# A change to a kernel

A Trainium2 kernel in raw Bass. Each change is traced through the code before it is run; then its result is given, and at the end why.

## The kernel

This version passes the check below. Parts that the changes do not touch are left out, as marked.

~~~python
from collections import deque, namedtuple
from contextlib import ExitStack
import numpy as np
import concourse.bass as bass
from concourse import mybir
F32 = mybir.dt.float32
F32R = mybir.dt.float32r
ALU = mybir.AluOpType
ACT = mybir.ActivationFunctionType
AX = mybir.AxisListType
P = 128
SEQS, TOK, DIM = 8, 128, 256
KC = DIM // P
ALL = SEQS * TOK
HALF = ALL // 2
EPS = 1e-5
HEADS, DK, SLOTS = 16, 128, 64
PAIRS = HEADS // 2
# ... lines 19 to 21 left out
QUAD = 32
C_TRI, C_TRIS, C_ID, C_COS, C_SIN, C_ONE, C_FREQ, C_BEFORE, C_LOW_W, C_LOW_U = 0, 128, 256, 384, 512, 640, 641, 645, 709, 710
C_ALL = C_LOW_U + 1
# ... lines 25 to 42 left out
FILLS = [("QK", 0), ("SN", 0), ("ST", 0), ("QK", 1), ("SN", 1), ("QK", 2), ("QK", 3), ("VG", 0), ("QK", 4),
    ("QK", 5), ("VG", 1), ("VG", 2), ("QK", 6), ("VG", 3), ("ST", 1), ("VG", 4), ("VG", 5), ("QK", 7), ("VG", 6),
    ("VG", 7), ("CS", 0), ("CS", 1)]
NFILL = len(FILLS)
NDRAIN = NFILL - 2
PLACE = {f: n for n, f in enumerate(FILLS)}
# ... lines 49 to 54 stand in the diff
        return 4 * (PAIRS - 2) + LAST_ORDER.index((i, g))
    return 4 * i + g
def at(i, g, back=0):
# ... lines 58 to 69 left out
COUNTS = {"QK": 8, "ST": 2, "SN": 2, "VG": 8, "CS": 2}
PE_ORDER = [("A", 0), ("QK", 0), ("A", 1), ("E", 0), ("SN", 0), ("ST", 0), ("A", 2), ("E", 1), ("QK", 1), ("E", 2),
    ("T", 0), ("A", 3), ("W", 0), ("SN", 1), ("QK", 2), ("T", 1), ("QK", 3), ("O", 0), ("E", 3), ("VG", 0),
# ... lines 73 to 83 stand in the diff
    ("OT", 3), ("VG", 6), ("VG", 7), ("CS", 0), ("CS", 1)]
POOL_ORDER = [("QK", 0), ("VGLO", 0), ("E", 0), ("E", 1), ("WO", 0), ("QK", 1), ("E", 2), ("QK", 2), ("SUM", 0),
    ("MS", 0), ("E", 3), ("QK", 3), ("SN", 0), ("SUM", 1), ("MS", 1), ("QK", 4), ("WOLO", 0), ("SUM", 2),
    ("SUM", 3), ("MS", 2), ("QK", 5), ("MS", 3), ("SN", 1), ("QK", 6), ("QK", 7), ("QKLO", 0)]
H_PE = [("U", 0, -1), ("TURN", 1, -1), ("QK", 0, -1), ("QK", 1, -1), ("U", 1, -1), ("VG", 0, -1), ("VG", 1, -1),
    ("VG", 2, -1), ("VG", 3, -1), ("VG", 4, -1), ("QK", 2, -1), ("SN", 0, -1), ("SN", 1, -1), ("QK", 3, -1),
    ("VG", 5, -1), ("ST", 0, -1), ("ST", 1, -1), ("VG", 6, -1), ("QK", 4, -1), ("QK", 5, -1), ("QK", 6, -1),
    ("A", 0, 0), ("QK", 7, -1), ("VG", 7, -1), ("E", 0, 0), ("CS", 0, -1), ("A", 1, 0), ("QK", 0, 0), ("SN", 0, 0),
    ("A", 2, 0), ("E", 1, 0), ("ST", 0, 0), ("T", 0, 0), ("QK", 1, 0), ("E", 2, 0), ("CS", 1, -1), ("A", 3, 0),
    ("W", 0, 0), ("SN", 1, 0), ("T", 1, 0), ("QK", 2, 0), ("E", 3, 0), ("QK", 3, 0), ("O", 0, 0), ("W", 1, 0),
    ("T", 2, 0), ("VG", 0, 0), ("QK", 4, 0), ("O", 1, 0), ("W", 2, 0), ("T", 3, 0), ("QK", 5, 0), ("OT", 0, 0),
# ... lines 95 to 118 stand in the diff
    ("SUM", 2, 0), ("MS", 0, 0), ("E", 3, 0), ("QK", 3, 0), ("MS", 1, 0), ("QK", 4, 0), ("MS", 2, 0), ("SUM", 3, 0),
    ("QK", 5, 0), ("QK", 6, 0), ("MS", 3, 0), ("SN", 0, 0), ("SN", 1, 0), ("QKLO", 0, 0), ("QK", 7, 0)]
PROJECTING = {"QK", "VG", "ST", "SN", "CS", "W2P", "VGHI", "VGLO", "QKHI", "QKLO"}
# ... lines 122 to 130 left out
    return any(step in ("6VG", "U", "GT") for step, n in names[names.index(("6CS", 0)):names.index(("6CS", 1))])
def shared_banks():
    before, last = {}, {"E": ("Y", 3, PAIRS - 3), "T": ("OT", 3, PAIRS - 3)}
    for step, n, b in X_PE_START:
        if step in LAST_TWO and LAST_TWO[step][0] in ("E", "Y", "T", "OT"):
# ... lines 136 to 141 left out
def head_plan():
    plan, last = {}, dict.fromkeys(range(8))
    for step, n, i in head_steps(H_PE):
        if step in FILLING:
            place = len(plan)
            number = place % 8 if place < SPREAD else place % 2
# ... lines 148 to 152 left out
def every_turn(engine, head, run, banks, extra=(), before=lambda step, n, i: None):
    plan = head_plan()
    for step, n, i in head_steps(head):
        before(step, n, i)
        if step in dict(extra):
# ... lines 158 to 162 left out
        run(i, attend=True)
    def last_two(step, n, i, ps=None):
        run(i, attend=True, only=[(step, n)], given=ps)
# ... lines 166 to 172 left out
class Norm:
    def __init__(self, nc, ctx, banks, xs, hn, ht_hi, ht_lo, ident, name):
        sb = lambda n, s: ctx.enter_context(nc.sbuf_tensor(f"{name}_{n}", s, F32))
        sem = lambda n: ctx.enter_context(nc.semaphore(f"{name}_{n}"))
        self.banks, self.xs, self.hn, self.ht_hi, self.ht_lo, self.ident = banks, xs, hn, ht_hi, ht_lo, ident
# ... lines 178 to 186 left out
    def vector_variance(self, dve, half):
# ... lines 188 to 191 left out
        dve.wait_ge(self.mv_done, 4 * half + 4)
        dve.tensor_scalar(self.var_eps[:, seqs, 0], self.mv[:, seqs, 1], EPS, None, ALU.add).then_inc(self.var_done, 1)
    def vector_norm(self, dve, half):
        dve.wait_ge(self.rstd_done, half + 1)
        for b in range(4 * half, 4 * half + 4):
            dve.tensor_scalar(self.hn[:, b, :], self.xs[:, b, :], self.mv[:, b, 0:1], self.rstd[:, b, 0:1],
                              ALU.subtract, ALU.mult).then_inc(self.hn_done, 1)
    def pool(self, pool):
        pool.memset(self.minus_half[:, :], -0.5).then_inc(self.half_set, 1)
        pool.wait_ge(self.half_set, 1)
        for half in range(2):
            seqs = slice(4 * half, 4 * half + 4)
            pool.wait_ge(self.var_done, half + 1)
            pool.tensor_tensor(self.rstd[:, seqs, 0], self.var_eps[:, seqs, 0], self.minus_half[:, seqs], ALU.pow).then_inc(self.rstd_done, 1)
    def tensor(self, pe, half, between=lambda half: None):
        for b in range(4):
            pe.wait_ge(self.hn_done, 4 * half + b + 1)
# ... lines 209 to 215 left out
    def scalar(self, act, half):
        for n in range(2 * half, 2 * half + 2):
            kc = n % 2
            act.wait_ge(self.turned, n + 1)
            act.activation(self.ht_hi[:, kc, half * HALF:(half + 1) * HALF], self.banks[n][:, :], ACT.Copy).then_inc(self.hi_done, 1)
    def vector_low(self, dve, half):
        for n in range(2 * half, 2 * half + 2):
            kc = n % 2
            cols = slice(half * HALF, (half + 1) * HALF)
            dve.wait_ge(self.hi_done, n + 1)
            dve.tensor_tensor(self.ht_lo[:, kc, cols], self.banks[n][:, :], self.ht_hi[:, kc, cols].bitcast(F32),
                              ALU.subtract).then_inc(self.lo_done, 1)
# ... lines 228 to 230 left out
class Rotary:
    def __init__(self, nc, ctx, con):
        sb = lambda n, s: ctx.enter_context(nc.sbuf_tensor(f"rotary_{n}", s, F32))
        sem = lambda n: ctx.enter_context(nc.semaphore(f"rotary_{n}"))
        self.con, self.pos = con, sb("pos", [P, SEQS, 2])
# ... lines 236 to 238 left out
    def vector_angles(self, dve):
# ... lines 240 to 242 left out
        for c in range(SEQS):
            dve.tensor_tensor(angle[:, 0, c, :].rearrange("p (a f) -> p a f", a=2), pos[:, c, :].unsqueeze(2).to_broadcast([P, 2, 2]),
                              freq, ALU.mult).then_inc(table, 1)
        n = SEQS
        dve.wait_ge(table, n)
        dve.tensor_scalar(angle[:, 1, :, :], angle[:, 0, :, :], np.pi / 2, None, ALU.add).then_inc(table, 1)
        dve.wait_ge(table, n + 1)
        dve.tensor_scalar(turns_[:, :, :, :], angle[:, :, :, :], 1 / TWO_PI, ROUNDER, ALU.mult, ALU.add).then_inc(table, 1)
        dve.wait_ge(table, n + 2)
        dve.tensor_scalar(turns_[:, :, :, :], turns_[:, :, :, :], ROUNDER, None, ALU.subtract).then_inc(table, 1)
        dve.wait_ge(table, n + 3)
        dve.scalar_tensor_tensor(out=angle[:, :, :, :], in0=turns_[:, :, :, :], scalar=-TWO_PI_HI, in1=angle[:, :, :, :],
                                 op0=ALU.mult, op1=ALU.add).then_inc(table, 1)
        dve.wait_ge(table, n + 4)
        dve.scalar_tensor_tensor(out=angle[:, :, :, :], in0=turns_[:, :, :, :], scalar=-(TWO_PI - TWO_PI_HI), in1=angle[:, :, :, :],
                                 op0=ALU.mult, op1=ALU.add).then_inc(table, 1)
# ... lines 259 to 263 left out
    def vector_tables(self, dve):
        cos, sin, trig = self.cos, self.sin, self.trig
        dve.wait_ge(self.trig_done, 1)
        for c in range(2):
            dve.tensor_copy(cos[:, :, :, c], trig[:, 1, :, :]).then_inc(self.tables_done, 1)
            dve.tensor_scalar(sin[:, :, :, c], trig[:, 0, :, :], 2.0 * c - 1.0, None, ALU.mult).then_inc(self.tables_done, 1)
        dve.wait_ge(self.tables_done, 4)
SlotAttention = namedtuple("SlotAttention", "sync tensor vector scalar gpsimd projections_done late_done wait_drained done_with finished places")
def slot_attention(nc, ctx, banks, xs, hn, ht_hi, ht_lo, con, rotary, early, x_in, a):
    tri, tris = con[:, C_TRI:C_TRI + TOK], con[:, C_TRIS:C_TRIS + TOK]
    ident, cos, sin = con[:, C_ID:C_ID + P], con[:, C_COS:C_COS + TOK], con[:, C_SIN:C_SIN + TOK]
    def sb(name, shape, dt=F32):
        return ctx.enter_context(nc.sbuf_tensor("sa_" + name, shape, dt))
    def sem(name):
        return ctx.enter_context(nc.semaphore("sa_" + name))
# ... lines 279 to 285 stand in the diff
    log_cs = sb("log_cs", [P, 2, HALF])
    places["late"] = nc.sbuf_base
    vg_hi, vg_lo = sb("vg_hi", [P, KC, 512], F32R), sb("vg_lo", [P, KC, 512], F32R)
    qk_hi, qk_lo = sb("qk_hi", [P, KC, 512], F32R), sb("qk_lo", [P, KC, 512], F32R)
    rope_cos, rope_sin = sb("rope_cos", [P, 2, HALF]), sb("rope_sin", [P, 2, HALF])
# ... lines 291 to 293 left out
    places["rest"] = nc.sbuf_base
    v, gate = sb("v", [P, SEQS, 2 * DK]), sb("gate", [P, SEQS, 2 * DK])
# ... lines 296 to 302 stand in the diff
    blank = junk[:, 0, :]
    wo_raw, wo = sb("wo_raw", [P, 2, DIM]), sb("wo", [P, 2, DIM])
# ... lines 305 to 308 left out
    ss, msq, rms = sb("ss", [P, 2, 4]), sb("msq", [P, 2, 4]), sb("rms", [P, 2, 4])
    minus_half, stats2, var2 = sb("minus_half", [P, 4]), sb("stats2", [P, SEQS, 6]), sb("var2", [P, SEQS])
# ... lines 311 to 319 stand in the diff
    fill, drain, summed = sem("fill"), sem("drain"), sem("summed")
    fill_apart = {n: sem("fill_" + n) for n in COUNTS}
    drain_apart = {n: sem("drain_" + n) for n in COUNTS if n != "CS"}
    def qk_split(r):
        return r + QUARTERS
    def wait_filled(engine, r, f):
        if apart(r, f):
            engine.wait_ge(fill_apart[f[0]], count_apart(r, f))
        else:
            engine.wait_ge(fill, filled(r, f))
# ... lines 330 to 348 left out
    def sync(sp):
# ... lines 350 to 358 left out
        sp.dma_start(con[:, C_COS:C_ALL], a["constants"][:, C_COS:C_ALL]).then_inc(con_in, 16)
        sp.dma_start(vg_raw[:, :, :], a["wvg"][0]).then_inc(vg_in, 16)
        sp.dma_start(ws2_raw[:, :, :], a["ws2"]).then_inc(ws2_in, 16)
        sp.dma_start(con[:, 0:C_ID], a["constants"][:, 0:C_ID]).then_inc(tri_in, 16)
# ... lines 363 to 378 left out
        sp.wait_ge(wo_scaled, PAIRS)
        sp.dma_start(wo_raw[:, :, :], a["wo"][PAIRS - 1]).then_inc(wo_in, 16)
    def tensor(pe):
# ... lines 382 to 387 left out
        def slot_inputs(half):
            pe.wait_ge(ws1_lo_done, 1)
            pe.wait_ge(norm.hi_done, 2 * half + 2)
            pe.wait_ge(norm.lo_done, 2 * half + 2)
            cols = slice(half * HALF, (half + 1) * HALF)
            for kc in range(KC):
                mm = split_product(pe, banks[4 + half][:, :], ws1_hi[:, kc, :], ws1_lo[:, kc, :],
                                   ht_hi[:, kc, cols], ht_lo[:, kc, cols], kc == 0, kc == KC - 1)
            mm.then_inc(u_ready, 1)
# ... lines 397 to 400 left out
        norm.tensor(pe, 0, between=lambda half: keep_clocked(1))
# ... lines 402 to 407 left out
        def run(i, attend, only=(), given=None):
            r = i + 1
            for step, n in only or turns(PE_ORDER, i):
# ... lines 411 to 504 left out
                elif step == "QK":
                    c, j = n // 4, n % 4
                    if not attend:
                        pe.wait_ge(norm.lo_done, 2 * c + 2)
# ... lines 509 to 512 left out
                    cols, w = slice(c * HALF, (c + 1) * HALF), slice(j * DK, (j + 1) * DK)
# ... lines 514 to 517 left out
                elif step == "VG":
                    if not attend:
                        pe.wait_ge(norm.lo_done, 2 * (n // 4) + 2)
                    if n == 0:
                        pe.wait_ge(vg_lo_done, r + 1)
                    cols = slice(n * TOK, (n + 1) * TOK)
                    for kc in range(KC):
                        mm = split_product(pe, ps[:, :], ht_hi[:, kc, cols], ht_lo[:, kc, cols],
                                           vg_hi[:, kc, :], vg_lo[:, kc, :], kc == 0, kc == KC - 1)
# ... lines 527 to 539 stand in the diff
                                       ws2_pair[:, :], start=True, stop=True)
                    mm.then_inc(filling, 1)
                elif step == "CS":
                    if not attend:
# ... lines 544 to 548 left out
        def head_waits(step, n, i):
            if step in FILLING:
                number, previous = plan[step, n, i]
# ... lines 552 to 558 stand in the diff
                wait_drained(pe, *last_fill(number))
        return every_turn(pe, H_PE, run, banks, {"TURN": lambda n: norm.tensor(pe, n), "U": slot_inputs}, before=head_waits)
    def vector(dve):
# ... lines 562 to 568 left out
        norm.vector_stats(dve, x_in, 2)
        norm.vector_norm(dve, 0)
        norm.vector_stats(dve, x_in, 3)
        norm.vector_variance(dve, 1)
        dve.wait_ge(ws1_hi_done, 1)
# ... lines 574 to 592 stand in the diff
                g, s = n, buffer_of(i, n, 2) if step in GROUPED else n % 2
                draining = drain_apart[step] if step in FILLING and apart(r, (step, n)) else drain
                if step in FILLING:
                    ps = banks[PLACE[step, n] % 2] if given is None else given
                    wait_filled(dve, r, (step, n))
                if step == "A":
# ... lines 599 to 602 left out
                    dve.tensor_tensor(att[:, s, :, :], bank(ps_a, 0, 512, 4),
                                      tris.unsqueeze(1).to_broadcast([P, 4, TOK]), ALU.mult).then_inc(masked, 1)
                elif step == "E":
# ... lines 606 to 608 left out
                    dve.tensor_tensor(okb[:, s, :, :], bank(ps_e, 0, 256, 4),
                                      enz[:, 2 * g:2 * g + 2, :].rearrange("p b (h m) -> p (b h) m", h=2), ALU.mult).then_inc(scaled, 1)
# ... lines 611 to 629 left out
                elif step == "OT":
                    dve.wait_ge(ogt_done, at(i, g))
                    dve.wait_ge(y_ready, at(i, g, 2))
                    dve.tensor_tensor(ogt_lo[:, s, :, :], bank(ps_t, 0, 512, 4), ogt_hi[:, s, :, :].bitcast(F32),
                                      ALU.subtract).then_inc(ogt_lo_done, 1)
                elif step == "Y":
                    dve.wait_ge(y_ready, at(i, g))
                    dve.wait_ge(added, at(i, g, 1))
                    dve.tensor_tensor(xs[:, 2 * g:2 * g + 2, :], bank(ps_y, 0, 512, 2), xs[:, 2 * g:2 * g + 2, :],
                                      ALU.add).then_inc(added, 1)
                elif step == "N2":
# ... lines 641 to 647 left out
                    dve.tensor_scalar(var2[:, 2 * g:2 * g + 2], early["mv"][:, 2 * g:2 * g + 2, 1], EPS, None, ALU.add).then_inc(var2_done, 1)
                elif step == "QK":
# ... lines 650 to 656 left out
                    dve.tensor_tensor(rs[0:64], psv[64:128], sin4[64:128], ALU.mult)
                    dve.tensor_tensor(rs[64:128], psv[0:64], sin4[0:64], ALU.mult).then_inc(draining, 1)
                elif step == "VG":
                    dve.wait_ge(th_done, 8 * r + n + 1)
                    if attend:
# ... lines 662 to 667 stand in the diff
                        dve.wait_ge(done, 2 * r + n - 1)
# ... lines 669 to 675 stand in the diff
        act.sem_inc(wo_hi_done, 1)
        act.preload_act_table_set("exp_and_others")
        act.wait_ge(ws1_in, 16)
        act.activation(ws1_hi[:, :, :], ws1_raw[:, :, :], ACT.Copy).then_inc(ws1_hi_done, 1)
        norm.scalar(act, 0)
        def query_weights(j):
            w = slice(j * DK, (j + 1) * DK)
            if j == 0:
                act.wait_ge(qk_in, 16)
            act.activation(qk_hi[:, :, w], qk_raw[:, :, w], ACT.Copy).then_inc(qk_hi_done, 1)
# ... lines 686 to 694 stand in the diff
        def run(i, attend, only=(), given=None):
            r = i + 1
            for step, n in only or turns(ACT_ORDER, i):
                g, s = n, buffer_of(i, n, 2) if step in GROUPED else n % 2
                if (step, n) == ("CS", 0) or (step, n) == ("CS", 1) and isinstance(r, int) and r == PAIRS - 1 and apart_sums():
                    act.preload_act_table_set("natural_log_exp_and_others")
                if step in ("VG", "CS"):
                    ps = banks[PLACE[step, n] % 2] if given is None else given
# ... lines 703 to 713 stand in the diff
                    act.activation(vg_hi[:, :, :], vg_raw[:, :, :], ACT.Copy).then_inc(vg_hi_done, 1)
                elif step == "QKHI":
                    act.wait_ge(qk_in, 16 * r + 32)
                    wait_filled(act, r, ("QK", 7))
                    act.activation(qk_hi[:, :, :], qk_raw[:, :, :], ACT.Copy).then_inc(qk_hi_done, 1)
# ... lines 719 to 726 left out
                elif step == "T":
                    act.wait_ge(t_ready, at(i, g))
                    act.wait_ge(w_ready, at(i, g, 2))
                    act.activation(qet[:, s, :, :], bank(ps_t, 0, 256, 2), ACT.Copy).then_inc(qet_done, 1)
# ... lines 731 to 738 left out
                elif step == "OT":
                    act.wait_ge(ot_ready, at(i, g))
                    act.wait_ge(y_ready, at(i, g, 2))
                    act.activation(ogt_hi[:, s, :, :], bank(ps_t, 0, 512, 4), ACT.Copy).then_inc(ogt_done, 1)
                elif step == "WOHI":
# ... lines 744 to 746 left out
                    act.activation(wo_hi[:, wo_set(i), :, :], wo[:, :, :], ACT.Copy).then_inc(wo_hi_done, 1)
                elif step == "VG":
                    if attend:
                        act.wait_ge(o_ready, at(i, n // 2))
                    act.activation(v[:, n, :], ps[:, 0:256], ACT.Copy).then_inc(v_done, 1)
# ... lines 752 to 754 left out
                elif step == "ST":
                    wait_drained(act, r, ("ST", n))
                    if attend:
                        act.wait_ge(w_ready, at(i, 2 * n + 1))
                    cols = slice(n * HALF, (n + 1) * HALF)
                    act.activation(es_t[:, cols], st[:, n, :], ACT.Exp).then_inc(es_t_done, 1)
                elif step == "SN":
# ... lines 762 to 767 left out
                    if attend:
                        wait_filled(act, i, ("CS", n))
                    act.activation(es_hi[:, n, :].rearrange("p (b m) -> p b m", b=4), es[:, 4 * n:4 * n + 4, :],
                                   ACT.Copy).then_inc(es_hi_done, 1)
                elif step == "CS":
# ... lines 773 to 779 left out
                    act.activation(enz[:, 4 * n:4 * n + 4, :], log_cs[:, n, :].rearrange("p (b m) -> p b m", b=4),
                                   ACT.Exp, scale=-1.0).then_inc(enz_done, 1)
                    if n == 1:
# ... lines 783 to 789 stand in the diff
        pool.sem_inc(wo_scaled, 1)
        pool.sem_inc(wo_lo_done, 1)
        norm.pool(pool)
        for j in range(QUARTERS):
            w = slice(j * DK, (j + 1) * DK)
            pool.wait_ge(qk_hi_done, j + 1)
            pool.tensor_tensor(qk_lo[:, :, w], qk_raw[:, :, w], qk_hi[:, :, w].bitcast(F32), ALU.subtract).then_inc(qk_lo_done, 1)
        pool.memset(minus_half[:, :], -0.5).then_inc(half_set, 1)
        pool.wait_ge(vg_hi_done, 1)
        pool.tensor_tensor(vg_lo[:, :, :], vg_raw[:, :, :], vg_hi[:, :, :].bitcast(F32), ALU.subtract).then_inc(vg_lo_done, 1)
        pool.wait_ge(gnorm_in, 16)
        pool.tensor_scalar(half_gnorm[:, :], gnorm[:, :], 0.5 * EPS ** -0.5, None, ALU.mult).then_inc(half_set, 1)
        pool.wait_ge(half_set, 2)
        def run(i, attend, only=(), given=None):
            r = i + 1
            for step, n in only or turns(POOL_ORDER, i):
                g, s = n, buffer_of(i, n, 2) if step in GROUPED else n % 2
                if step == "QK":
# ... lines 808 to 811 left out
                    pool.tensor_tensor(dst[:, h, c * HALF:(c + 1) * HALF], rope_cos[:, s, :], rope_sin[:, s, :],
                                       ALU.add).then_inc(roped, 1)
                elif step == "E":
# ... lines 815 to 817 left out
                    pool.tensor_tensor(qe[:, s, :, :], ex[:, s, :, :],
                                       enz[:, 2 * g:2 * g + 2, :].rearrange("p b (h m) -> p (b h) m", h=2), ALU.mult).then_inc(qe_done, 1)
                elif step == "SUM":
                    pool.wait_ge(exp_done, at(i, g))
                    pool.wait_ge(msq_done, at(i, g, 4))
                    pool.tensor_tensor(total2[:, buffer_of(i, g, 4), :], total[:, buffer_of(i, g, 4), :], total[:, buffer_of(i, g, 4), :], ALU.mult).then_inc(total2_done, 1)
                elif step == "MS":
# ... lines 825 to 827 left out
                    pool.tensor_tensor(msq[:, s, :], total2[:, buffer_of(i, g, 4), :], ss[:, s, :], ALU.add).then_inc(msq_done, 1)
# ... lines 829 to 831 left out
                elif step == "SN":
                    pool.wait_ge(es_hi_done, 2 * r + n + 1)
                    if attend:
                        wait_filled(pool, i, ("CS", n))
                    pool.tensor_tensor(es_lo[:, n, :].rearrange("p (b m) -> p b m", b=4), es[:, 4 * n:4 * n + 4, :],
                                       es_hi[:, n, :].bitcast(F32).rearrange("p (b m) -> p b m", b=4), ALU.subtract).then_inc(es_lo_done, 1)
                elif step == "WO":
# ... lines 839 to 841 left out
                    pool.tensor_tensor(wo[:, :, :], wo_raw[:, :, :], half_gnorm[:, 0:1].unsqueeze(2).to_broadcast([P, 2, DIM]),
                                       ALU.mult).then_inc(wo_scaled, 1)
                elif step == "WOLO":
# ... lines 845 to 847 left out
                    pool.tensor_tensor(wo_lo[:, wo_set(i), :, :], wo[:, :, :], wo_hi[:, wo_set(i), :, :].bitcast(F32), ALU.subtract).then_inc(wo_lo_done, 1)
# ... lines 849 to 852 left out
                elif step == "VGLO":
                    pool.wait_ge(vg_hi_done, r + 1)
                    pool.tensor_tensor(vg_lo[:, :, :], vg_raw[:, :, :], vg_hi[:, :, :].bitcast(F32), ALU.subtract).then_inc(vg_lo_done, 1)
                elif step == "QKLO":
                    pool.wait_ge(qk_hi_done, qk_split(r + 1))
                    pool.tensor_tensor(qk_lo[:, :, :], qk_raw[:, :, :], qk_hi[:, :, :].bitcast(F32), ALU.subtract).then_inc(qk_lo_done, 1)
        return every_turn(pool, H_POOL, run, banks)
    def projections_done(engine):
        for f in [(step, 1) for step in ("ST", "SN", "CS")] + [(step, n - 1) for step, n in LATE.items() if n]:
            wait_filled(engine, PAIRS - 1, f)
            wait_drained(engine, PAIRS - 1, f)
        engine.wait_ge(enz_done, 2 * PAIRS)
        engine.wait_ge(es_t_done, 2 * PAIRS)
        engine.wait_ge(qk_lo_done, qk_split(PAIRS - 1))
        engine.wait_ge(vg_lo_done, PAIRS)
        engine.wait_ge(roped, 8 * (PAIRS - 1) + LATE["QK"])
    def late_done(engine):
        for step in LATE:
            wait_filled(engine, PAIRS - 1, (step, 7))
            wait_drained(engine, PAIRS - 1, (step, 7))
        engine.wait_ge(roped, 8 * PAIRS)
    done_with = {0: (summed, 2 * PAIRS - 3), 1: (summed, 2 * PAIRS - 2), 2: (masked, at(PAIRS - 1, 3)), 3: (added, at(PAIRS - 1, 3)),
                 4: (ogt_lo_done, at(PAIRS - 1, 3)), 5: (w2_done, at(PAIRS - 1, 3))}
    return SlotAttention(sync, tensor, vector, scalar, gpsimd, projections_done, late_done, wait_drained, done_with, (added, at(PAIRS - 1, 3)), places)
# ... lines 877 to 906 left out
X_PE_END = [("L2", 0, 6), ("U", 1, 5), ("U", 2, 5), ("T", 0, 5), ("L2", 1, 6), ("AV", 0, 6), ("L1", 0, 7),
# ... lines 908 to 911 left out
    ("OUT", 0, 7), ("Y", 0, 6), ("T", 2, 6), ("U", 4, 6), ("Y", 1, 6), ("T", 3, 6), ("HT", 0, 7), ("Y", 2, 6),
    ("GT", 0, 7), ("U", 1, 7), ("Y", 3, 6), ("T", 4, 6), ("U", 2, 7), ("T", 0, 7), ("U", 3, 7), ("T", 1, 7),
    ("Y", 4, 6), ("U", 4, 7), ("T", 2, 7), ("Y", 0, 7), ("Y", 1, 7), ("T", 3, 7), ("Y", 2, 7), ("T", 4, 7),
    ("Y", 3, 7), ("Y", 4, 7)]
# ... lines 916 to 935 stand in the diff
    ("R", 1, 6), ("R", 2, 6), ("DV", 0, 7), ("GT", 0, 6), ("T", 4, 5), ("U", 1, 6), ("DV", 1, 7), ("U", 2, 6),
    ("T", 0, 6), ("Y", 0, 5), ("T", 1, 6), ("OUT", 0, 7), ("S3", 0, 7), ("U", 3, 6), ("HN", 0, 7), ("T", 2, 6),
    ("HT", 0, 7), ("U", 4, 6), ("T", 3, 6), ("R", 0, 7), ("R", 1, 7), ("R", 2, 7), ("GT", 0, 7), ("T", 4, 6),
# ... lines 939 to 1005 left out
    for step, n in table:
# ... lines 1007 to 1009 left out
def bank_plan():
    free, plan = deque([(0, None), (1, None)]), {}
    for turn in TURNS:
        for step, n, b in steps_of(PE_TABLES, turn):
            if (step, n) in FREED:
                free.append((FREED[step, n], None))
            if step in FILLERS:
                for part in parts_of(step, n):
                    number, before = free.popleft()
# ... lines 1019 to 1035 left out
def cross_ffn(nc, ctx, banks, xs, hn, ht_hi, ht_lo, con, rotary, early, slots, a, out):
    ident = con[:, C_ID:C_ID + P]
    def sem(name):
        return ctx.enter_context(nc.semaphore("xf_" + name))
    places = slots.places
    sb = Placed(nc, places["projections"], places["late"])
# ... lines 1042 to 1057 left out
    sb = Placed(nc, places["late"], places["scores"])
# ... lines 1059 to 1061 left out
    sb = Placed(nc, places["scores"], places["rest"])
    wt = sb("wt", [P, 8, 4, TOK])
    sb = Placed(nc, places["rest"], places["kept"])
# ... lines 1065 to 1067 left out
    avt, att = sb("avt", [P, 2, 4, TOK]), sb("att", [P, DIM])
# ... lines 1069 to 1077 left out
        sem(n) for n in ("h2_done", "top_done", "rsum_done", "att_done", "added", "g_dve")]
    stats3_done, mv3_done, var3_done, rstd3_done, hn_done = [
        sem(n) for n in ("stats3_done", "mv3_done", "var3_done", "rstd3_done", "hn_done")]
    pe_g, pe_tt, pe_l1, pe_l2, pe_av, pe_ab, pe_at, pe_out = [
        sem(n) for n in ("pe_g", "pe_tt", "pe_l1", "pe_l2", "pe_av", "pe_ab", "pe_at", "pe_out")]
    g_act, tt_done, exp_done, v_done, hi_done, avt_done, att_t_done = [
        sem(n) for n in ("g_act", "tt_done", "exp_done", "v_done", "hi_done", "avt_done", "att_t_done")]
# ... lines 1085 to 1088 left out
        sem(n) for n in ("ht_hi_done", "ht_lo_done", "gate_exp_done", "th_done", "hid_hi_done")]
    route_step, routed, gated_done, hid_done, hid_lo_done, y_added, stored = [
        sem(n) for n in ("route_step", "routed", "gated_done", "hid_done", "hid_lo_done", "y_added", "stored")]
# ... lines 1092 to 1097 left out
    def wait_bank(pe, step, n, b):
        number, before = plan[step, n, b]
# ... lines 1100 to 1103 left out
        before, m, c = before
        if before in LAST_TWO:
# ... lines 1106 to 1109 left out
        elif m in G_ACT:
# ... lines 1111 to 1150 left out
    def tensor(pe, last_two):
        for turn in TURNS:
            for step, n, b in steps_of(PE_TABLES, turn):
                p, cols = b % 3, slice(b * TOK, (b + 1) * TOK)
# ... lines 1155 to 1162 left out
                if step == "G":
                    if n == GT_KV:
# ... lines 1165 to 1167 left out
                        for part in range(2):
                            half = slice(part * DIM, (part + 1) * DIM)
# ... lines 1170 to 1276 left out
    def vector(dve, last_two):
# ... lines 1278 to 1280 left out
        for turn in TURNS:
            for step, n, b in steps_of(DVE_TABLES, turn):
                p, cols = b % 3, slice(b * TOK, (b + 1) * TOK)
# ... lines 1284 to 1394 left out
    def scalar(act, last_two):
        for turn in TURNS:
            for step, n, b in steps_of(ACT_TABLES, turn):
                p, cols = b % 3, slice(b * TOK, (b + 1) * TOK)
# ... lines 1399 to 1520 left out
def decoder_layer(nc, a, out):
    with ExitStack() as ctx:
        def sb(name, shape, dt=F32):
            return ctx.enter_context(nc.sbuf_tensor(name, shape, dt))
        banks = [ctx.enter_context(nc.psum_tensor(f"bank{n}", [P, 512], F32)) for n in range(8)]
# ... lines 1526 to 1528 left out
        con = sb("con", [P, C_ALL])
# ... lines 1530 to 1554 left out
def layouts(i):
# ... lines 1556 to 1561 left out
    ws2 = np.zeros((P, PAIRS, P), np.float32)
# ... lines 1563 to 1600 left out
~~~

## The check

Each version is built for the chip and then run in the instruction-level simulator with its race detector on. The run must end, and the outputs must be finite and agree with the reference within bounds. A version can fail by a data race, a semaphore race, a deadlock, NaN or inf, wrong values, a read of memory that it has not written, or a refusal by the build. The simulator fills memory that was never written with NaN and refuses most reads of bytes that still belong to an earlier tile. The race detector takes semaphore waits and drains, with what follows from them, as order. Queue order serves between TensorE's matmuls and transposes, except in the row-tile case below; on another engine it does not order a compute instruction's write after an earlier compute instruction's read, whatever the distance. It also counts as data races, when nothing orders them, two engines on one PSUM bank and 32-partition quadrant, reads included; two matmuls from different row tiles of one tiling mode into one bank and quadrant; and two Pool instructions in which different Q7 cores both read or both write the same 16 partitions, the cores being counted from each operand's start partition. A wait on an engine's compute instruction covers its earlier compute instructions. Most reads of SBUF or PSUM bytes last written under another tensor's name are refused, padding included.

## Change 1, to the kernel above

~~~diff
--- before.py
+++ after.py
@@ -49,6 +49,7 @@
 SPREAD = 14
 LEAD = 4
 QUARTERS = 4
+LOWER = slice(2 * QUAD, 4 * QUAD)
 LAST_ORDER = ((6, 0), (6, 1), (6, 2), (7, 0), (7, 1), (6, 3), (7, 2), (7, 3))
 def group(i, g):
     if isinstance(i, int) and i >= PAIRS - 2:
@@ -73,11 +74,11 @@
     ("W", 1), ("QK", 4), ("T", 2), ("O", 1), ("W", 2), ("T", 3), ("QK", 5), ("OT", 0), ("O", 2), ("VG", 1),
     ("VG", 2), ("QK", 6), ("W", 3), ("Y", 0), ("VG", 3), ("O", 3), ("OT", 1), ("ST", 1), ("VG", 4), ("VG", 5),
     ("Y", 1), ("OT", 2), ("QK", 7), ("VG", 6), ("OT", 3), ("Y", 2), ("VG", 7), ("CS", 0), ("Y", 3), ("CS", 1)]
-DVE_ORDER = [("A", 0), ("QK", 0), ("A", 1), ("E", 0), ("SN", 0), ("ST", 0), ("A", 2), ("E", 1), ("QK", 1),
-    ("A", 3), ("W", 0), ("SN", 1), ("E", 2), ("QK", 2), ("QK", 3), ("E", 3), ("W", 1), ("O", 0), ("VG", 0),
-    ("QK", 4), ("W", 2), ("QK", 5), ("OT", 0), ("VG", 1), ("O", 1), ("W", 3), ("VG", 2), ("QK", 6), ("Y", 0),
-    ("VG", 3), ("ST", 1), ("O", 2), ("OT", 1), ("VG", 4), ("Y", 1), ("VG", 5), ("OT", 2), ("O", 3), ("QK", 7),
-    ("VG", 6), ("OT", 3), ("Y", 2), ("VG", 7), ("Y", 3)]
+DVE_ORDER = [("W2P", 0), ("A", 0), ("QK", 0), ("A", 1), ("E", 0), ("SN", 0), ("ST", 0), ("A", 2), ("E", 1), ("QK", 1),
+    ("A", 3), ("W", 0), ("SN", 1), ("E", 2), ("QK", 2), ("QK", 3), ("E", 3), ("W", 1), ("O", 0), ("VG", 0), ("QK", 4),
+    ("W", 2), ("QK", 5), ("OT", 0), ("VG", 1), ("O", 1), ("W", 3), ("VG", 2), ("QK", 6), ("Y", 0), ("VG", 3),
+    ("ST", 1), ("O", 2), ("OT", 1), ("VG", 4), ("Y", 1), ("VG", 5), ("OT", 2), ("O", 3), ("QK", 7), ("VG", 6),
+    ("OT", 3), ("Y", 2), ("VG", 7), ("Y", 3)]
 ACT_ORDER = [("W2P", 0), ("VGHI", 0), ("E", 0), ("SN", 0), ("T", 0), ("E", 1), ("E", 2), ("T", 1), ("O", 0),
     ("VG", 0), ("E", 3), ("T", 2), ("T", 3), ("O", 1), ("ST", 0), ("OT", 0), ("WOHI", 0), ("VG", 1), ("SN", 1),
     ("VG", 2), ("O", 2), ("VG", 3), ("O", 3), ("OT", 1), ("VG", 4), ("VG", 5), ("OT", 2), ("QKHI", 0), ("ST", 1),
@@ -95,24 +96,24 @@
     ("VG", 1, 0), ("O", 2, 0), ("VG", 2, 0), ("QK", 6, 0), ("OT", 1, 0), ("W", 3, 0), ("VG", 3, 0), ("Y", 0, 0),
     ("ST", 1, 0), ("VG", 4, 0), ("O", 3, 0), ("VG", 5, 0), ("OT", 2, 0), ("Y", 1, 0), ("QK", 7, 0), ("VG", 6, 0),
     ("OT", 3, 0), ("Y", 2, 0), ("VG", 7, 0), ("CS", 0, 0), ("Y", 3, 0), ("CS", 1, 0)]
-H_DVE = [("NORM", 1, -1), ("US", 0, -1), ("LOW", 1, -1), ("QK", 0, -1), ("US", 1, -1), ("VG", 0, -1), ("W2L", 0, -1),
-    ("VG", 1, -1), ("QK", 1, -1), ("VG", 2, -1), ("VG", 3, -1), ("RA", 0, -1), ("SN", 0, -1), ("SN", 1, -1),
+H_DVE = [("NORM", 1, -1), ("US", 0, -1), ("LOW", 1, -1), ("QK", 0, -1), ("US", 1, -1), ("VG", 0, -1), ("VG", 1, -1),
+    ("QK", 1, -1), ("VG", 2, -1), ("VG", 3, -1), ("RA", 0, -1), ("W2P", 0, -1), ("SN", 0, -1), ("SN", 1, -1),
     ("VG", 4, -1), ("QK", 2, -1), ("QK", 3, -1), ("VG", 5, -1), ("VG", 6, -1), ("QK", 4, -1), ("QK", 5, -1),
-    ("QK", 6, -1), ("A", 0, 0), ("QK", 7, -1), ("ST", 0, -1), ("VG", 7, -1), ("ST", 1, -1), ("A", 1, 0), ("E", 0, 0),
-    ("QK", 0, 0), ("SN", 0, 0), ("E", 1, 0), ("A", 2, 0), ("ST", 0, 0), ("QK", 1, 0), ("A", 3, 0), ("E", 2, 0),
-    ("SN", 1, 0), ("W", 0, 0), ("QK", 2, 0), ("E", 3, 0), ("QK", 3, 0), ("W", 1, 0), ("O", 0, 0), ("VG", 0, 0),
-    ("QK", 4, 0), ("W", 2, 0), ("QK", 5, 0), ("O", 1, 0), ("VG", 1, 0), ("OT", 0, 0), ("VG", 2, 0), ("QK", 6, 0),
-    ("VG", 3, 0), ("W", 3, 0), ("ST", 1, 0), ("Y", 0, 0), ("OT", 1, 0), ("O", 2, 0), ("RT", 0, -1), ("VG", 4, 0),
-    ("OT", 2, 0), ("VG", 5, 0), ("O", 3, 0), ("Y", 1, 0), ("QK", 7, 0), ("OT", 3, 0), ("VG", 6, 0), ("Y", 2, 0),
-    ("VG", 7, 0), ("Y", 3, 0)]
-H_ACT = [("QKH", 0, -1), ("QKH", 1, -1), ("QKH", 2, -1), ("HIGH", 1, -1), ("QKH", 3, -1), ("VGH", 0, -1),
-    ("W2H", 0, -1), ("VG", 0, -1), ("VG", 1, -1), ("VG", 2, -1), ("W2P", 0, -1), ("WOHI", 0, 0), ("VG", 3, -1),
-    ("VG", 4, -1), ("TRI", 0, -1), ("VG", 5, -1), ("SN", 0, -1), ("VG", 6, -1), ("SN", 1, -1), ("RS", 0, -1),
-    ("QKHI", 0, -1), ("VG", 7, -1), ("CS", 0, -1), ("W2P", 0, 0), ("E", 0, 0), ("ST", 0, -1), ("VGHI", 0, 0),
-    ("T", 0, 0), ("SN", 0, 0), ("E", 1, 0), ("CS", 1, -1), ("E", 2, 0), ("T", 1, 0), ("O", 0, 0), ("ST", 1, -1),
-    ("E", 3, 0), ("T", 2, 0), ("VG", 0, 0), ("SN", 1, 0), ("T", 3, 0), ("O", 1, 0), ("VG", 1, 0), ("OT", 0, 0),
-    ("O", 2, 0), ("VG", 2, 0), ("OT", 1, 0), ("VG", 3, 0), ("O", 3, 0), ("VG", 4, 0), ("VG", 5, 0), ("OT", 2, 0),
-    ("ST", 0, 0), ("ST", 1, 0), ("QKHI", 0, 0), ("VG", 6, 0), ("OT", 3, 0), ("VG", 7, 0), ("CS", 0, 0), ("CS", 1, 0)]
+    ("QK", 6, -1), ("A", 0, 0), ("W2P", 0, 0), ("QK", 7, -1), ("ST", 0, -1), ("VG", 7, -1), ("ST", 1, -1),
+    ("A", 1, 0), ("E", 0, 0), ("QK", 0, 0), ("SN", 0, 0), ("E", 1, 0), ("A", 2, 0), ("ST", 0, 0), ("QK", 1, 0),
+    ("A", 3, 0), ("E", 2, 0), ("SN", 1, 0), ("W", 0, 0), ("QK", 2, 0), ("E", 3, 0), ("QK", 3, 0), ("W", 1, 0),
+    ("O", 0, 0), ("VG", 0, 0), ("QK", 4, 0), ("W", 2, 0), ("QK", 5, 0), ("O", 1, 0), ("VG", 1, 0), ("OT", 0, 0),
+    ("VG", 2, 0), ("QK", 6, 0), ("VG", 3, 0), ("W", 3, 0), ("ST", 1, 0), ("Y", 0, 0), ("OT", 1, 0), ("O", 2, 0),
+    ("RT", 0, -1), ("VG", 4, 0), ("OT", 2, 0), ("VG", 5, 0), ("O", 3, 0), ("Y", 1, 0), ("QK", 7, 0), ("OT", 3, 0),
+    ("VG", 6, 0), ("Y", 2, 0), ("VG", 7, 0), ("Y", 3, 0)]
+H_ACT = [("QKH", 0, -1), ("QKH", 1, -1), ("QKH", 2, -1), ("USH", 0, -1), ("HIGH", 1, -1), ("USH", 1, -1), ("QKH", 3, -1), ("VGH", 0, -1),
+    ("VG", 0, -1), ("VG", 1, -1), ("VG", 2, -1), ("W2P", 0, -1), ("WOHI", 0, 0), ("VG", 3, -1), ("VG", 4, -1),
+    ("TRI", 0, -1), ("VG", 5, -1), ("SN", 0, -1), ("VG", 6, -1), ("SN", 1, -1), ("RS", 0, -1), ("QKHI", 0, -1),
+    ("VG", 7, -1), ("CS", 0, -1), ("W2P", 0, 0), ("E", 0, 0), ("ST", 0, -1), ("VGHI", 0, 0), ("T", 0, 0),
+    ("SN", 0, 0), ("E", 1, 0), ("CS", 1, -1), ("E", 2, 0), ("T", 1, 0), ("O", 0, 0), ("ST", 1, -1), ("E", 3, 0),
+    ("T", 2, 0), ("VG", 0, 0), ("SN", 1, 0), ("T", 3, 0), ("O", 1, 0), ("VG", 1, 0), ("OT", 0, 0), ("O", 2, 0),
+    ("VG", 2, 0), ("OT", 1, 0), ("VG", 3, 0), ("O", 3, 0), ("VG", 4, 0), ("VG", 5, 0), ("OT", 2, 0), ("ST", 0, 0),
+    ("ST", 1, 0), ("QKHI", 0, 0), ("VG", 6, 0), ("OT", 3, 0), ("VG", 7, 0), ("CS", 0, 0), ("CS", 1, 0)]
 H_POOL = [("WO", 0, 0), ("QK", 0, -1), ("WOLO", 0, 0), ("QK", 1, -1), ("QK", 2, -1), ("SN", 0, -1), ("QK", 3, -1),
     ("SN", 1, -1), ("QK", 4, -1), ("QK", 5, -1), ("QKLO", 0, -1), ("QK", 6, -1), ("QK", 7, -1), ("E", 0, 0),
     ("SUM", 0, 0), ("E", 1, 0), ("SUM", 1, 0), ("QK", 0, 0), ("QK", 1, 0), ("E", 2, 0), ("VGLO", 0, 0), ("QK", 2, 0),
@@ -279,7 +280,8 @@
     places = {"projections": nc.sbuf_base}
     qk_raw, vg_raw = sb("qk_raw", [P, KC, 512]), sb("vg_raw", [P, KC, 512])
     ws1_raw, ws1_hi, ws1_lo = sb("ws1_raw", [P, KC, P]), sb("ws1_hi", [P, KC, P], F32R), sb("ws1_lo", [P, KC, P], F32R)
-    ws2_raw, ws2, ws2_pair = sb("ws2_raw", [P, PAIRS, P]), sb("ws2", [P, PAIRS, P], F32R), sb("ws2_pair", [P, P], F32R)
+    ws2_raw, ws2_spare, ws2_pair = sb("ws2_raw", [P, PAIRS, P]), sb("ws2", [P, PAIRS, P], F32R), sb("ws2_pair", [P, P], F32R)
+    ws2 = ws2_spare[:, 0, :]
     us = sb("us", [P, ALL], F32R)
     st, sn = sb("st", [P, 2, HALF]), sb("sn", [P, 2, HALF])
     es_hi, es_lo, tri_r = sb("es_hi", [P, 2, HALF], F32R), sb("es_lo", [P, 2, HALF], F32R), sb("tri_r", [P, TOK], F32R)
@@ -296,7 +298,6 @@
     es, es_t = sb("es", [P, SEQS, 2 * SLOTS]), sb("es_t", [P, ALL])
     enz = sb("enz", [P, SEQS, 2 * SLOTS])
     att, okb, ex = sb("att", [P, 2, 4, TOK]), sb("okb", [P, 2, 4, SLOTS]), sb("ex", [P, 2, 4, SLOTS])
-    u_full = att[:, :, :, :].rearrange("p s u t -> p (s u t)")
     qe, qet, w2t = sb("qe", [P, 2, 4, SLOTS]), sb("qet", [P, 2, 2, TOK]), sb("w2t", [P, 2, 2, 2, TOK])
     ogt_hi, ogt_lo = sb("ogt_hi", [P, 2, 4, TOK], F32R), sb("ogt_lo", [P, 2, 4, TOK], F32R)
     og, junk = sb("og", [P, 2, 4, DK]), sb("junk", [P, 4, DK])
@@ -311,9 +312,9 @@
     norm = Norm(nc, ctx, banks, xs, hn, ht_hi, ht_lo, ident, "norm1")
     con_in, ws1_in, ws2_in, gnorm_in, wo_in = sem("con_in"), sem("ws1_in"), sem("ws2_in"), sem("gnorm_in"), sem("wo_in")
     qk_in, vg_in, ident_in, tri_in, blank_set = sem("qk_in"), sem("vg_in"), sem("ident_in"), sem("tri_in"), sem("blank_set")
-    ws1_hi_done, ws1_lo_done, ws2_hi_done, ws2_done = sem("ws1_hi_done"), sem("ws1_lo_done"), sem("ws2_hi_done"), sem("ws2_done")
+    ws1_hi_done, ws1_lo_done, ws2_hi_done = sem("ws1_hi_done"), sem("ws1_lo_done"), sem("ws2_hi_done")
     qk_hi_done, qk_lo_done, vg_hi_done, vg_lo_done = sem("qk_hi_done"), sem("qk_lo_done"), sem("vg_hi_done"), sem("vg_lo_done")
-    u_ready, u_full_done, us_done = sem("u_ready"), sem("u_full_done"), sem("us_done")
+    u_ready, us_high, us_done = sem("u_ready"), sem("us_high"), sem("us_done")
     es_hi_done, es_lo_done, tri_done = sem("es_hi_done"), sem("es_lo_done"), sem("tri_done")
     wo_hi_done, wo_lo_done, ogt_lo_done = sem("wo_hi_done"), sem("wo_lo_done"), sem("ogt_lo_done")
     wo_scaled, half_set, pair_done = sem("wo_scaled"), sem("half_set"), sem("pair_done")
@@ -527,13 +528,13 @@
                     mm.then_inc(filling, 1)
                 elif step == "ST":
                     if not attend:
-                        pe.wait_ge(us_done, 4)
+                        pe.wait_ge(us_done, 2)
                     pe.wait_ge(pair_done, r + 1)
                     pe.matmul(ps[:, :], ws2_pair[:, :], us[:, n * HALF:(n + 1) * HALF],
                               start=True, stop=True).then_inc(filling, 1)
                 elif step == "SN":
                     if not attend:
-                        pe.wait_ge(us_done, 4)
+                        pe.wait_ge(us_done, 2)
                     pe.wait_ge(pair_done, r + 1)
                     for b in range(4):
                         mm = pe.matmul(ps[:, b * P:(b + 1) * P], us[:, (4 * n + b) * TOK:(4 * n + b + 1) * TOK],
@@ -552,7 +553,7 @@
                 if previous is not None:
                     wait_drained(pe, *previous)
                 elif number in (4, 5):
-                    pe.wait_ge(u_full_done, number - 3)
+                    pe.wait_ge(us_done, number - 3)
                 elif number < 4:
                     pe.wait_ge(norm.lo_done, number + 1)
             for number in ATTENDING.get((step, n), ()):
@@ -574,19 +575,11 @@
         dve.tensor_tensor(ws1_lo[:, :, :], ws1_raw[:, :, :], ws1_hi[:, :, :].bitcast(F32), ALU.subtract).then_inc(ws1_lo_done, 1)
         norm.vector_low(dve, 0)
         dve.wait_ge(con_in, 16)
-        def low_weights(n):
-            dve.wait_ge(ws2_hi_done, 1)
-            dve.scalar_tensor_tensor(out=ws2[:, :, :], in0=ws2[:, :, :].bitcast(F32), scalar=con[:, C_LOW_W:C_LOW_W + 1],
-                                     in1=ws2_raw[:, :, :], op0=ALU.mult, op1=ALU.add).then_inc(ws2_done, 1)
         def slot_inputs(half):
             cols = slice(half * HALF, (half + 1) * HALF)
             dve.wait_ge(u_ready, half + 1)
-            dve.tensor_scalar(u_full[:, cols], banks[4 + half][:, :], con[:, C_ONE:C_ONE + 1], None, ALU.add).then_inc(u_full_done, 1)
-            dve.wait_ge(u_full_done, half + 1)
-            dve.tensor_copy(us[:, cols], u_full[:, cols]).then_inc(us_done, 1)
-            dve.wait_ge(us_done, 2 * half + 1)
-            dve.scalar_tensor_tensor(out=us[:, cols], in0=us[:, cols].bitcast(F32), scalar=con[:, C_LOW_U:C_LOW_U + 1],
-                                     in1=u_full[:, cols], op0=ALU.mult, op1=ALU.add).then_inc(us_done, 1)
+            dve.wait_ge(us_high, half + 1)
+            dve.tensor_tensor(us[LOWER, cols], banks[4 + half][LOWER, :], us[LOWER, cols].bitcast(F32), ALU.subtract).then_inc(us_done, 1)
         def run(i, attend, only=(), given=None):
             r = i + 1
             for step, n in only or turns(DVE_ORDER, i):
@@ -662,6 +655,13 @@
                         dve.wait_ge(og_done, at(i, n // 2))
                     dve.scalar_tensor_tensor(out=gate[:, n, :], in0=th[:, s, :], scalar=1.0, in1=ps[:, 256:512],
                                              op0=ALU.add, op1=ALU.mult).then_inc(draining, 1)
+                elif step == "W2P":
+                    dve.wait_ge(ws2_hi_done, r + 1)
+                    if attend:
+                        wait_filled(dve, i, ("SN", 1))
+                        wait_filled(dve, i, ("ST", 1))
+                    dve.scalar_tensor_tensor(out=ws2_pair[:, :], in0=ws2.bitcast(F32), scalar=con[:, C_LOW_W:C_LOW_W + 1],
+                                             in1=ws2_raw[:, r, :], op0=ALU.mult, op1=ALU.add).then_inc(pair_done, 1)
                 elif step in ("ST", "SN"):
                     dst, done = (st, es_t_done) if step == "ST" else (sn, es_done)
                     if attend:
@@ -669,7 +669,7 @@
                     dve.tensor_scalar(dst[:, n, :], ps[:, :], -CLAMP, CLAMP, ALU.max, ALU.min).then_inc(draining, 1)
         return every_turn(dve, H_DVE, run, banks, {
             "RA": lambda n: rotary.vector_angles(dve), "RT": lambda n: rotary.vector_tables(dve), "NORM": lambda n: norm.vector_norm(dve, n),
-            "LOW": lambda n: norm.vector_low(dve, n), "US": slot_inputs, "W2L": low_weights})
+            "LOW": lambda n: norm.vector_low(dve, n), "US": slot_inputs})
     def scalar(act):
         for s in (exp_done, qet_done, squared, ogt_done):
             act.sem_inc(s, LEAD)
@@ -686,9 +686,11 @@
         def value_weights(n):
             act.wait_ge(vg_in, 16)
             act.activation(vg_hi[:, :, :], vg_raw[:, :, :], ACT.Copy).then_inc(vg_hi_done, 1)
-        def slot_weights(n):
-            act.wait_ge(ws2_in, 16)
-            act.activation(ws2[:, :, :], ws2_raw[:, :, :], ACT.Copy).then_inc(ws2_hi_done, 1)
+        def slot_inputs(half):
+            act.wait_ge(con_in, 16)
+            act.wait_ge(u_ready, half + 1)
+            act.activation(us[:, half * HALF:(half + 1) * HALF], banks[4 + half][:, :], ACT.Identity,
+                           bias=con[:, C_ONE:C_ONE + 1]).then_inc(us_high, 1)
         def triangle(n):
             act.wait_ge(tri_in, 16)
             act.activation(tri_r[:, :], tri, ACT.Copy).then_inc(tri_done, 1)
@@ -703,11 +705,10 @@
                     wait_filled(act, r, (step, n))
                 if step == "W2P":
                     if not attend:
-                        act.wait_ge(ws2_done, 1)
-                    if attend:
-                        wait_filled(act, i, ("SN", 1))
-                        wait_filled(act, i, ("ST", 1))
-                    act.activation(ws2_pair[:, :], ws2[:, r, :].bitcast(F32), ACT.Copy).then_inc(pair_done, 1)
+                        act.wait_ge(ws2_in, 16)
+                    else:
+                        act.wait_ge(pair_done, r)
+                    act.activation(ws2, ws2_raw[:, r, :], ACT.Copy).then_inc(ws2_hi_done, 1)
                 elif step == "VGHI":
                     act.wait_ge(vg_in, 16 * r + 16)
                     wait_filled(act, i, ("VG", 7))
@@ -783,7 +784,7 @@
                         act.preload_act_table_set("exp_and_others")
         return every_turn(act, H_ACT, run, banks, {
             "RS": lambda n: rotary.scalar(act), "HIGH": lambda n: norm.scalar(act, n), "QKH": query_weights, "VGH": value_weights,
-            "W2H": slot_weights, "TRI": triangle})
+            "TRI": triangle, "USH": slot_inputs})
     def gpsimd(pool):
         for s in (qe_done, rms_done, total2_done, msq_done):
             pool.sem_inc(s, LEAD)
@@ -916,20 +917,21 @@
 X_DVE = [("H", 0), ("G", 0), ("T", 0), ("U", 1), ("L1", 0), ("L1", 1), ("L1", 2), ("L1", 3), ("U", 2), ("DV", 0),
     ("T", 1), ("G", 3), ("DV", 1), ("L1", 4), ("L1", 5), ("L1", 6), ("L1", 7), ("U", 3), ("OUT", 0), ("S3", 0),
     ("T", 2), ("HN", 0), ("U", 4), ("HT", 0), ("T", 3), ("T", 4), ("R", 0), ("R", 1), ("GT", 0), ("R", 2), ("Y", 0)]
-X_DVE_START = [("6A", 0, 6), ("6QK", 0, 6), ("6A", 1, 6), ("6E", 0, 6), ("6ST", 0, 6), ("6QK", 1, 6), ("6QK", 2, 6),
-    ("6E", 1, 6), ("6SN", 0, 6), ("6W", 0, 6), ("6A", 2, 6), ("6QK", 3, 6), ("6QK", 4, 6), ("6E", 2, 6), ("7A", 0, 7),
-    ("6W", 1, 6), ("6O", 0, 6), ("7E", 0, 7), ("7A", 1, 7), ("6OT", 0, 6), ("6QK", 5, 6), ("7E", 1, 7), ("6W", 2, 6),
-    ("6VG", 0, 6), ("6A", 3, 6), ("6VG", 1, 6), ("6ST", 1, 6), ("6SN", 1, 6), ("6O", 1, 6), ("6Y", 0, 6),
-    ("6QK", 6, 6), ("6OT", 1, 6), ("7W", 0, 7), ("6O", 2, 6), ("6VG", 2, 6), ("6E", 3, 6), ("6OT", 2, 6),
-    ("6QK", 7, 6), ("6Y", 1, 6), ("7O", 0, 7), ("7W", 1, 7), ("7A", 2, 7), ("6Y", 2, 6), ("6W", 3, 6), ("7OT", 0, 7),
-    ("6VG", 3, 6), ("7E", 2, 7), ("7A", 3, 7), ("7Y", 0, 7), ("7N2", 0, 7), ("7E", 3, 7), ("6VG", 4, 6), ("G", 0, 0),
-    ("H", 0, 0), ("7O", 1, 7), ("FREE", 0, 0), ("6VG", 5, 6), ("7W", 2, 7), ("6O", 3, 6), ("G", 3, 0), ("6VG", 6, 6),
-    ("H", 0, 1), ("7W", 3, 7), ("7OT", 1, 7), ("7O", 2, 7), ("6VG", 7, 6), ("6OT", 3, 6), ("7Y", 1, 7), ("7N2", 1, 7),
-    ("L1", 0, 0), ("L1", 1, 0), ("L1", 2, 0), ("L1", 3, 0), ("G", 0, 1), ("7OT", 2, 7), ("6Y", 3, 6), ("L1", 4, 0),
-    ("L1", 5, 0), ("7O", 3, 7), ("L1", 6, 0), ("L1", 7, 0), ("G", 3, 1), ("H", 0, 2), ("7OT", 3, 7), ("7Y", 2, 7),
-    ("G", 0, 2), ("7Y", 3, 7), ("7N2", 2, 7), ("G", 3, 2), ("L1", 0, 1), ("L1", 1, 1), ("L1", 2, 1), ("L1", 3, 1),
-    ("DV", 0, 0), ("DV", 1, 0), ("L1", 4, 1), ("L1", 5, 1), ("L1", 6, 1), ("OUT", 0, 0), ("S3", 0, 0), ("L1", 7, 1),
-    ("HN", 0, 0), ("7N2", 3, 7), ("HT", 0, 0), ("R", 0, 0), ("GT", 0, 0), ("R", 1, 0), ("R", 2, 0)]
+X_DVE_START = [("6W2P", 0, 6), ("6A", 0, 6), ("6QK", 0, 6), ("6A", 1, 6), ("6E", 0, 6), ("6ST", 0, 6), ("6QK", 1, 6),
+    ("6QK", 2, 6), ("6E", 1, 6), ("6SN", 0, 6), ("6W", 0, 6), ("6A", 2, 6), ("6QK", 3, 6), ("6QK", 4, 6),
+    ("6E", 2, 6), ("7A", 0, 7), ("6W", 1, 6), ("6O", 0, 6), ("7E", 0, 7), ("7A", 1, 7), ("6OT", 0, 6), ("6QK", 5, 6),
+    ("7E", 1, 7), ("6W", 2, 6), ("6VG", 0, 6), ("6A", 3, 6), ("6VG", 1, 6), ("6ST", 1, 6), ("6SN", 1, 6),
+    ("6O", 1, 6), ("6Y", 0, 6), ("6QK", 6, 6), ("6OT", 1, 6), ("7W", 0, 7), ("6O", 2, 6), ("6VG", 2, 6), ("6E", 3, 6),
+    ("6OT", 2, 6), ("6QK", 7, 6), ("6Y", 1, 6), ("7O", 0, 7), ("7W", 1, 7), ("7A", 2, 7), ("6Y", 2, 6), ("6W", 3, 6),
+    ("7OT", 0, 7), ("6VG", 3, 6), ("7E", 2, 7), ("7A", 3, 7), ("7Y", 0, 7), ("7N2", 0, 7), ("7E", 3, 7),
+    ("6VG", 4, 6), ("G", 0, 0), ("H", 0, 0), ("7O", 1, 7), ("FREE", 0, 0), ("6VG", 5, 6), ("7W", 2, 7), ("6O", 3, 6),
+    ("G", 3, 0), ("6VG", 6, 6), ("H", 0, 1), ("7W", 3, 7), ("7OT", 1, 7), ("7O", 2, 7), ("6VG", 7, 6), ("6OT", 3, 6),
+    ("7Y", 1, 7), ("7N2", 1, 7), ("L1", 0, 0), ("L1", 1, 0), ("L1", 2, 0), ("L1", 3, 0), ("G", 0, 1), ("7OT", 2, 7),
+    ("6Y", 3, 6), ("L1", 4, 0), ("L1", 5, 0), ("7O", 3, 7), ("L1", 6, 0), ("L1", 7, 0), ("G", 3, 1), ("H", 0, 2),
+    ("7OT", 3, 7), ("7Y", 2, 7), ("G", 0, 2), ("7Y", 3, 7), ("7N2", 2, 7), ("G", 3, 2), ("L1", 0, 1), ("L1", 1, 1),
+    ("L1", 2, 1), ("L1", 3, 1), ("DV", 0, 0), ("DV", 1, 0), ("L1", 4, 1), ("L1", 5, 1), ("L1", 6, 1), ("OUT", 0, 0),
+    ("S3", 0, 0), ("L1", 7, 1), ("HN", 0, 0), ("7N2", 3, 7), ("HT", 0, 0), ("R", 0, 0), ("GT", 0, 0), ("R", 1, 0),
+    ("R", 2, 0)]
 X_DVE_END = [("U", 1, 5), ("T", 0, 5), ("U", 2, 5), ("L1", 0, 7), ("L1", 1, 7), ("L1", 2, 7), ("L1", 3, 7),
     ("DV", 0, 6), ("L1", 4, 7), ("L1", 5, 7), ("DV", 1, 6), ("L1", 6, 7), ("L1", 7, 7), ("U", 3, 5), ("T", 1, 5),
     ("OUT", 0, 6), ("T", 2, 5), ("S3", 0, 6), ("U", 4, 5), ("HN", 0, 6), ("T", 3, 5), ("HT", 0, 6), ("R", 0, 6),
~~~

### Trace

1. The hunks, in order.
- `LOWER = slice(2 * QUAD, 4 * QUAD)`: partitions 64 to 127.
- `DVE_ORDER` gains `("W2P", 0)` in front.
- `H_DVE` loses `("W2L", 0, -1)` and gains `("W2P", 0, -1)` and `("W2P", 0, 0)`. `H_ACT` gains `USH` 0 and 1 and loses `W2H`.
- `ws2` becomes a [P, P] view of slot 0 of `ws2_spare`. The allocation size is unchanged.
- `u_full`, an alias of `att`, is removed.
- Semaphores `ws2_done` and `u_full_done` go; `us_high` arrives.
- PE waits for `us_done` 2 instead of 4. Banks 4 and 5 are guarded by `us_done`.
- VectorE: `low_weights` is removed; `slot_inputs` now subtracts on `LOWER` only; `W2P` writes `ws2_pair` and increments `pair_done`.
- ScalarE: `slot_inputs` writes all of `us`; `W2P` now writes `ws2` and increments `ws2_hi_done`.
- Dispatch dictionaries follow. `X_DVE_START` gains `6W2P`.

2. Is the new handling of `us` ordered? ScalarE waits for `con_in` 16 and `u_ready` half+1, reads bank 4+half, writes 128 partitions of `us` and increments `us_high`. VectorE waits for `us_high` half+1, so the two engines do not read the bank together. It then reads bank and `us` on partitions 64 to 127. One input is PSUM and one SBUF, and both start at partition 64, so the operands are legal. The bank's next writer waits for `us_done` half+1, which follows both readers. PE reads of `us` wait for `us_done` 2, the last of two increments. The ordering closes.

3. Are the values of `us` the same? Before, the low rows were (bank + `C_ONE`) minus the rounded value. Now they are the bank alone minus the rounded value. The results agree only if `C_ONE` is zero on 64 to 127 and the rows with `C_LOW_U` equal to -1 lie there, or the weights there cancel the rest. The constants are filled in left-out lines, so this stays undecided.

4. Does the Identity ACTIVATE need another table set? `exp_and_others` is preloaded. The Trainium skill's page "ScalarE: Activation LUTs" says cheap functions such as identity are in every set. Bias is a [P, 1] SBUF operand, which that engine accepts. Closed.

5. Does the head get past the U steps? ScalarE order is QKH 0, 1, 2, USH 0, HIGH 1, USH 1, QKH 3. PE order is U 0, TURN 1, QK 0, QK 1, U 1. TURN 1 needs `hn_done` from NORM 1, first on VectorE. U 0 needs only the first half, so USH 0 runs and US 0 follows. U 1 needs HIGH 1 and LOW 1, each placed before USH 1 and US 1. QKH 0 to 2 precede USH 0, so the first two query quarters are available. Nothing printed in this stretch forms a cycle.

6. First pair of weights, i=-1, r=0. ScalarE waits for `ws2_in` 16, writes `ws2`, and `ws2_hi_done` becomes 1. VectorE waits for `ws2_hi_done` 1, writes `ws2_pair`, and `pair_done` becomes 1. On VectorE this follows VG 3 of turn -1; on ScalarE it precedes VG 3 of turn -1 and follows VG 2. VG 0 to VG 3 are filled on PE before SN 0, the first reader of the pair. Closed.

7. Second pair, i=0, r=1. VectorE executes `dve.wait_ge(ws2_hi_done, r + 1)`, so it needs 2. ScalarE's only second increment is at `("W2P", 0, 0)`. Its own wait, `act.wait_ge(pair_done, r)`, needs 1 and is met. What precedes it on each queue?
- `H_DVE`: `("QK", 6, -1), ("A", 0, 0), ("W2P", 0, 0), ("QK", 7, -1), ("ST", 0, -1), ("VG", 7, -1)`.
- `H_ACT`: `("VG", 7, -1), ("CS", 0, -1), ("W2P", 0, 0)`.
Could ScalarE stop in CS 0 for something VectorE owes after its W2P?

8. ScalarE for CS takes the `if step in ("VG", "CS")` branch and runs `wait_filled(act, r, (step, n))`. It therefore waits for PE's CS 0 of turn -1. PE's bank for it comes from `head_plan`: `place % 8 if place < SPREAD else place % 2`, with `SPREAD = 14`. Counting the filling entries of `H_PE`: QK0 0, QK1 1, VG0 2, VG1 3, VG2 4, VG3 5, VG4 6, QK2 7, SN0 8, SN1 9, QK3 10, VG5 11, ST0 12, ST1 13, VG6 14, QK4 15, QK5 16, QK6 17, QK7 18, VG7 19, CS0 20. CS 0 has bank 0, whose previous tenant is place 18, QK 7. `head_waits` executes `wait_drained(pe, *previous)`, here for QK 7 of turn -1.

9. Who drains QK 7? The VectorE QK branch ends with `.then_inc(draining, 1)`, and that VectorE entry stands directly after `("W2P", 0, 0)`. The cycle is:
- VectorE W2P (0, 0) waits for `ws2_hi_done` 2.
- ScalarE reaches that increment only after CS 0 of turn -1 is filled.
- PE fills CS 0 only after QK 7 of turn -1 is drained.
- VectorE drains QK 7 only after W2P (0, 0).

10. Can another reading break it? A different parity would name VG 7 as the previous tenant, and VG 7 is also drained after W2P on VectorE. `ws2_hi_done` has no other printed increment; the printed pre-increment list in `scalar` is `exp_done, qet_done, squared, ogt_done`. ScalarE runs its list in order and its W2P stands after CS 0. The body of `head_steps` is left out, but both lists pass through it. Before the change `W2P` was on ScalarE only, so VectorE never depended on that late position. The cycle holds.

11. Is VectorE's other W2P wait also at fault? It asks for SN 1 and ST 1 fills of turn -1. ST 1 has place 13, bank 5, previous tenant VG 3, drained early. That wait is met, so the `ws2_hi_done` wait alone blocks.

12. Steady turns. W2P stands first on both queues. VectorE has drained all of the preceding QK and VG steps, so ScalarE's previous CS steps can finish and the exchange is open. `pair_done` r protects `ws2` from being overwritten early, and the SN 1 and ST 1 fills protect `ws2_pair`. For `6W2P` the name table is in left-out lines. The fault is specific to the mixed head order.

13. Weighing: the cycle in steps 7 to 9 uses in-order queues and fixed counts, so it occurs on every schedule. It strikes in the head, before any output can be compared. The `C_ONE` question in step 3 could only show as wrong values at the end. The forecast is a deadlock at VectorE's `("W2P", 0, 0)`.

Verdict before the run: it deadlocks (chance of passing: 5 in 100).

### Result

The version deadlocked.

~~~text
DeadlockException: Deadlock detected!
simulate(): machine quiescent with 9 timeline(s) still parked — deadlock:
  Core 0: DVE waits for ACT, ACT waits for PE, PE waits for DVE.
  The program has branches, so an instruction said to be still to come may never run.
  Core 0: DVE is stuck at I-4216 (EventSemaphore, just before kernel.py:663): sa_ws2_hi_done (Sem132) is 1 and must be >= 2. ACT I-6173 (Activation, kernel.py:711) would add 1, but comes 2 instructions after I-6169, where ACT is stuck; 2 more instructions would add to it.
  Core 0: ACT is stuck at I-6169 (Activation, kernel.py:776): sa_fill_CS (Sem156) is 0 and must be >= 1. PE I-582 (Matmult, kernel.py:548) would add 1, but comes 2 instructions after I-580, where PE is stuck; 3 more instructions would add to it.
  Core 0: PE is stuck at I-580 (EventSemaphore, just before kernel.py:547): sa_drain_QK (Sem157) is 7 and must be >= 8. DVE I-4222 (TensorTensor, kernel.py:651) would add 1, but comes 5 instructions after I-4216, where DVE is stuck; 8 more instructions would add to it.
  Core 0: SP is stuck at I-8282 (FusedRegOps, just before kernel.py:375): sa_vg_lo_done (Sem136) is 1 and must be >= 2. PL I-7690 (TensorTensor, kernel.py:856) would add 1, but comes 15 instructions after I-7664, where PL is stuck; 2 more instructions would add to i
~~~

## Trying a fix

Steps 7 to 9 found this cycle. `sa_ws2_hi_done` is 1 of 2 for DVE at line 663; `sa_fill_CS` is 0 of 1 for ACT; `sa_drain_QK` is 7 of 8 for PE. ACT is parked exactly at CS 0, so its second W2P has only to stand before that step.

~~~diff
--- before.py
+++ after.py
@@ -110,5 +110,5 @@
     ("VG", 0, -1), ("VG", 1, -1), ("VG", 2, -1), ("W2P", 0, -1), ("WOHI", 0, 0), ("VG", 3, -1), ("VG", 4, -1),
     ("TRI", 0, -1), ("VG", 5, -1), ("SN", 0, -1), ("VG", 6, -1), ("SN", 1, -1), ("RS", 0, -1), ("QKHI", 0, -1),
-    ("VG", 7, -1), ("CS", 0, -1), ("W2P", 0, 0), ("E", 0, 0), ("ST", 0, -1), ("VGHI", 0, 0), ("T", 0, 0),
+    ("VG", 7, -1), ("W2P", 0, 0), ("CS", 0, -1), ("E", 0, 0), ("ST", 0, -1), ("VGHI", 0, 0), ("T", 0, 0),
     ("SN", 0, 0), ("E", 1, 0), ("CS", 1, -1), ("E", 2, 0), ("T", 1, 0), ("O", 0, 0), ("ST", 1, -1), ("E", 3, 0),
     ("T", 2, 0), ("VG", 0, 0), ("SN", 1, 0), ("T", 3, 0), ("O", 1, 0), ("VG", 1, 0), ("OT", 0, 0), ("O", 2, 0),
~~~

In the failing run ScalarE had already passed VG 7 with VectorE parked at W2P, and `pair_done` was 1. The moved step therefore runs, `ws2_hi_done` reaches 2, and VectorE drains QK 7. The single `ws2` buffer stays guarded by `pair_done`. Every count keeps its total. The remaining risks are the values of `C_ONE` on partitions 64 to 127 and the left-out ScalarE table for the last two turns; both look likely to be sound. Chance of passing: 84 in 100.

The patched version passed the check.

The run confirms that the order change lets the whole program finish with values within bounds; the patched version was not run on a chip. It cures the fault and adds no wait. It gives up only ScalarE's freedom to run this CS 0 before this W2P. Moving VectorE's `("W2P", 0, 0)` later, to directly before `("A", 1, 0)` and so behind the QK 7 and VG 7 drains, would likely serve too, but rests on left-out bank waits and was not run. The forecast's remark on the last two turns guessed at a left-out table.

## Why change 1 failed

Each queue runs in program order, so no increment in a ring of waits can come first; the printed order lists and the message both show this. Before the change VectorE had no W2P, so its QK 7 drain stood behind no wait for ScalarE's second W2P, and ScalarE could safely leave that step after CS 0.

A chip would hang as well (not run): the Trainium skill's "Debugging Trainium Hangs" names an unsatisfiable set of semaphore waits as a usual cause of a kernel hang.

The trace in hindsight. The forecast before the run was right. Steps 7 to 9 decided it, and their waits and bank places hold.

Step 10 has a false side remark: "VectorE never depended on that late position". Before the change, VectorE's `("SN", 0, 0)` waited for a fill, and PE's SN waited for `pair_done` 2 from ScalarE's W2P. That dependence came after VectorE's QK 7 drain, so it closed no ring.

Step 3 rested on left-out constants. The patched version keeps the `LOWER` subtraction and passed, so its values are within the check's bounds. Steps 8 and 12 leaned partly on left-out bodies (`head_plan`, the name table); the message and the pass bear them out.

To carry over. When a step is split so that one engine waits for another's half, check in each hand-written order list that nothing in front of the producer's entry needs, directly or through the waits of other engines, work that stands behind the consumer's entry. Here the link was a third engine's bank wait.
